# A change to a kernel

A Trainium2 kernel in raw Bass. Each change is traced through the code before it is run; then its result is given, and at the end why.

## The inputs

From the reference program:

~~~python
kernel_name = 'mk_xattn_ffn_d2_seqx_r8_52d185'
~~~

The reference program's inputs, by name, type and shape:

~~~text
x: float32 [4, 256, 256]
ctx_512: float32 [4, 256, 64]
mask_SxS2_bk1: bool [256, 256]
mask_BxS2_bf0: bool [4, 256]
L0_xattn_Wq: float32 [2048, 256]
L0_xattn_w_kc_q: float32 [16, 128, 192]
L0_xattn_w_kc_kv: float32 [16, 128, 64]
L0_xattn_W_qr: float32 [16, 192, 64]
L0_xattn_W_kr: float32 [16, 64, 64]
L0_xattn_Wo: float32 [256, 2048]
L0_ffn_w_fc: float32 [1024, 256]
L0_ffn_w_proj: float32 [256, 1024]
L1_xattn_Wq: float32 [64, 64]
L1_xattn_bq: float32 [64]
L1_xattn_Wk: float32 [64, 64]
L1_xattn_bk: float32 [64]
L1_ffn_w_router: float32 [256]
L1_ffn_b_router: float32 []
L1_ffn_norm1_w: float32 [256]
L1_ffn_wv: float32 [256, 256]
L1_ffn_bv: float32 [256]
L1_ffn_wo: float32 [256, 256]
L1_ffn_norm2_w: float32 [256]
L1_ffn_w_gate: float32 [256, 704]
L1_ffn_w_up: float32 [256, 704]
L1_ffn_w_down: float32 [704, 256]
~~~

## The kernel

This version passes the check below. Parts that the changes do not touch are left out, as marked.

~~~python
from contextlib import ExitStack
import concourse.bass as bass
from concourse import mybir
ALU = mybir.AluOpType
ACT = mybir.ActivationFunctionType
AX = mybir.AxisListType.X
F32 = mybir.dt.float32
F32R = mybir.dt.float32r
BF16 = mybir.dt.bfloat16
U16 = mybir.dt.uint16
U8 = mybir.dt.uint8
ABSMAX = bass.bass_isa.ReduceOp.absmax
P = 128
B, S, D = 4, 256, 256
TOK = B * S
NT = TOK // P
DK = D // P
H, K, DC, DCQ, R = 16, 128, 64, 192, 64
PAIRS = H // 2
RT = 2 * DCQ // P
CH = 512
FF0 = 4 * D
FT0 = FF0 // P
FF1 = 704
FT1 = -(-FF1 // P)
# ... lines 26 to 66 stand in the diff
W8_PIECES = 2 * DK * FF0 // PIECE
C_WQ = 0
# ... lines 69 to 75 left out
A_ID = 0
# ... lines 77 to 79 left out
B_CQ = 0
# ... lines 81 to 84 left out
def build(nc, x, ctx_t, ctx_n, blob, const_a, const_b, wq1_t, wk1_t, attn_mask, key_mask,
          w_fc_t, w_proj_t, small, w_router, wv_t, wo, w_gate, w_up, w_down, out):
    with ExitStack() as ctx:
        def sb(name, shape, dt=F32):
            return ctx.enter_context(nc.sbuf_tensor(name, shape, dt))
# ... lines 90 to 96 left out
        ktmp = sb("ktmp", [P, TOK])
        weights_only = ctx.enter_context(ExitStack())
# ... lines 99 to 105 stand in the diff
        wfc8 = sb("wfc8", [P, DK, FF0], BF16)
        wpr8 = sb("wpr8", [P, FT0, D], BF16)
# ... lines 108 to 125 left out
        pad = sb("pad", [P, P])[:]
        ones = sb("ones", [P, P])[:]
        wcol = sb("wcol", [P, 1])
        wdiag = sb("wdiag", [P, 2])
        ws = sb("ws", [P, 2])
        wsi = sb("wsi", [P, 2])
        wsi20 = sb("wsi20", [P, 2])
# ... lines 133 to 138 left out
        wd = sb("wd", [P, FT1, D])
        wd_high = sb("wd_high", [P, FT1, D], F32R)
        wd_rest = sb("wd_rest", [P, FT1, D], F32R)
        with ExitStack() as loop_only:
            def part(name, shape, dt=F32R):
# ... lines 144 to 150 stand in the diff
            w1 = [[part(f"w1_{j}_{i}", [P, DK, 2 * DCQ]) for i in range(2)] for j in range(2)]
            wqk = [part(f"wqk_{j}", [P, 2 * P], F32) for j in range(2)]
            uT = [part(f"uT_{j}", [P, CH], F32) for j in range(2)]
# ... lines 154 to 159 stand in the diff
        tail_all = sb("tail_all", [P, 2 * 2 * RT * CH])
        qk1 = sb("qk1", [P, NT, S])
        mbias = sb("mbias", [P, NT, S])
# ... lines 163 to 184 left out
        wst = xn[:].rearrange("p t d -> p (t d)")
        wst2 = ctxT[:].rearrange("p a t -> p (a t)")
# ... lines 187 to 192 left out
        hm = [bf_m[:, 0, :], bf_m[:, 1, :], prob[0][:].rearrange("p a s -> p (a s)").bitcast(BF16)]
        wg = blobs[:, 0:DK * FF1].rearrange("p (a b) -> p a b", a=DK)
        wu = blobs[:, DK * FF1:2 * DK * FF1].rearrange("p (a b) -> p a b", a=DK)
        wvo = cb[:, 0:DK * D].rearrange("p (a b) -> p a b", a=DK)
# ... lines 197 to 206 stand in the diff
        d_id, d_first, shift_ready = sem("d_id"), sem("d_first"), sem("shift_ready")
        ones_ready = sem("ones_ready")
        d_blob = [sem(f"d_blob{i}") for i in range(NBLOB)]
        d_wqk1, d_fc, d_pr, d_ffn1, d_wvo, d_out = (sem(n) for n in
# ... lines 211 to 216 left out
        turned_copied = sem("turned_copied")
        qk_ready, qk_copied = sem("qk_ready"), sem("qk_copied")
        kv_turned, kv_ready, kva_ready = (sem(n) for n in ("kv_turned", "kv_ready", "kva_ready"))
        prep_ready, w1_high, w1_parts = sem("prep_ready"), sem("w1_high"), sem("w1_parts")
        wqk_ready = sem("wqk_ready")
        wkvo_ready = sem("wkvo_ready")
        turned_high = sem("turned_high")
        rot_ready, joined = sem("rot_ready"), sem("joined")
        ctx1_here, q_ready = sem("ctx1_here"), sem("q_ready")
        u_ready, u_copied = sem("u_ready"), sem("u_copied")
        scores_ready, max_ready, probs_ready = sem("scores_ready"), sem("max_ready"), sem("probs_ready")
        probsT_ready, probsT_copied = sem("probsT_ready"), sem("probsT_copied")
        sum_turned, normed, pv_ready, cT_copied = sem("sum_turned"), sem("normed"), sem("pv_ready"), sem("cT_copied")
        attn_ready, x1_ready = sem("attn_ready"), sem("x1_ready")
        wmax_ready, wmax_turned, wdiag_ready = sem("wmax_ready"), sem("wmax_turned"), sem("wdiag_ready")
        wmax_here, wscale_ready, wcast_ready, w8_ready = (sem(n) for n in
# ... lines 233 to 256 left out
        wd_rounded, wd_low, down_taken = sem("wd_rounded"), sem("wd_low"), sem("down_taken")
        ident = ca[:, A_ID:A_ID + P]
        cosq = cb[:, B_CQ:B_CQ + RT * S].rearrange("p (r s) -> p r s", r=RT)
# ... lines 260 to 262 left out
        def w1_parts_of(w, i, folded):
            heads = folded[:, 0:2 * DCQ].rearrange("p (h u n) -> p h u n", h=2, u=2)
            shared = w[:, i, 2 * P:3 * P].rearrange("p (u h n) -> p h u n", u=2, h=2)
            return ((w[:, i, 0:2 * P].rearrange("p (h u n) -> p h u n", h=2, u=2), heads[:, :, :, 0:DC]),
                    (shared, heads[:, :, :, DC:HALF]))
        def w8_piece(j):
            half, lo = j // (W8_PIECES // 2), j % (W8_PIECES // 2) * PIECE
            dst = (wfc8, wpr8)[half][:].rearrange("p a b -> p (a b)")
# ... lines 271 to 277 stand in the diff
            return h_rows[:, t, :]
        def atbuf(t):
# ... lines 280 to 300 left out
        wd_parts = ((slice(0, P), slice(0, WD_CUT[0])), (slice(0, P), slice(WD_CUT[0], WD_CUT[1])),
# ... lines 302 to 304 left out
        def _(sp):
# ... lines 306 to 314 left out
            sp.dma_start(wb[1], blob[1]).then_inc(d_blob[1], 16)
            sp.dma_start(sm[:], small).then_inc(d_small, 16)
            sp.wait_ge(turned, 4)
            sp.dma_start(wst.rearrange("p (k f) -> p k f", k=DK),
                         w_fc_t.rearrange("(k p) f -> p k f", p=P)).then_inc(d_fc, 16)
            sp.wait_ge(kv_ready, 1)
            sp.dma_start(wst2.rearrange("p (k f) -> p k f", k=FT0),
                         w_proj_t.rearrange("(k p) f -> p k f", p=P)).then_inc(d_pr, 16)
            for f in range(NBLOB, PAIRS):
                sp.wait_ge(prep_ready, PREPS * (f - NBLOB + 1))
                sp.dma_start(wb[f % NBLOB], blob[f]).then_inc(d_blob[f % NBLOB], 16)
                if f == NBLOB:
                    blocks = FF1 // P
                    sp.dma_start(wd[:, 0:blocks, :],
                                 w_down[0:blocks * P, :].rearrange("(k p) f -> p k f", p=P)).then_inc(d_ffn1, 16)
                    sp.dma_start(wd[0:FF1 - blocks * P, blocks, :], w_down[blocks * P:FF1, :]).then_inc(d_ffn1, 16)
# ... lines 331 to 337 stand in the diff
            sp.dma_start(mA[:], attn_mask.rearrange("(a p) s -> p a s", p=P)).then_inc(d_mask, 16)
            sp.dma_start(mK[:].rearrange("p b s -> p (b s)"),
                         key_mask.rearrange("(o b) s -> o (b s)", o=1).to_broadcast([P, TOK])).then_inc(d_mask, 16)
            sp.dma_start(wvs[:], wv_t.rearrange("(k p) f -> p k f", p=P)).then_inc(d_wvo, 16)
            sp.dma_start(wos[:], wo.rearrange("(k p) f -> p k f", p=P)).then_inc(d_wvo, 16)
            sp.dma_start(wr[:], w_router.rearrange("(o d) -> o d", o=1).to_broadcast([P, D])).then_inc(d_router, 16)
            out_v = out.rearrange("(t p) d -> p t d", p=P)
            for t in range(NT):
                sp.wait_ge(y_ready, t + 1)
                sp.dma_start(out_v[:, t, :], qk1[:, t, :]).then_inc(d_out, 16)
            sp.wait_ge(d_out, 16 * NT)
        @block.gpsimd
        def _(pool):
            steps = [0]
            def in_order(ins):
                steps[0] += 1
                ins.then_inc(pool_step, 1)
                pool.wait_ge(pool_step, steps[0])
# ... lines 356 to 363 left out
            def join(n, r):
                pool.wait_ge(rot_ready, RT * n + r + 1)
                low, up, rz = rots(n)
                if r == 2:
                    pool.tensor_tensor(rz[:, 0, :], rz[:, 0, :], rz[:, 1, :], ALU.add).then_inc(joined, 1)
                else:
                    pool.tensor_tensor(low[:, r, :], low[:, r, :], up[:, r, :], ALU.add).then_inc(joined, 1)
            def norm_probs(n):
                pool.wait_ge(sum_turned, n + 1)
                p = prob[n % PROBS]
                pool.tensor_tensor(p[:], p[:], rinv[:, n % PROBS, :].unsqueeze(2).to_broadcast([P, 2, S]),
                                   ALU.mult).then_inc(normed, 1)
# ... lines 376 to 392 left out
            pool.tensor_tensor(kv_rows, kv_rows, kt.rearrange("p b a d -> p (b a) d"), ALU.add).then_inc(kva_ready, 1)
            join(0, 0)
            join(0, 1)
            join(0, 2)
# ... lines 397 to 408 stand in the diff
                in_order(pool.memset(bvb[:, k, :], 1.0))
                ins = pool.tensor_scalar(bvb[:, k, :], bvb[:, k, :], sm[:, M_BV + k:M_BV + k + 1], None, ALU.mult)
# ... lines 411 to 462 left out
        def _(act):
# ... lines 464 to 467 left out
            def fold_copy(f, i):
                pW = fold_bank(f, i)
                act.wait_ge(prep_ready, PREPS * f + i + 1)
                if i < 2:
                    for to, src in w1_parts_of(w1[f % 2][0], i, pW):
                        ins = act.copy(to, src)
                    ins.then_inc(w1_high, 1)
                elif i == 2:
                    act.copy(wqk[f % 2][:], pW[:, 0:2 * P]).then_inc(wqk_ready, 1)
                else:
                    act.copy(wkvo[:, f, :], pW[:, 0:D]).then_inc(wkvo_ready, 1)
# ... lines 479 to 482 left out
            for t in range(4, NT):
                act.activation(xn[:, t, :], xs[:, t, :], ACT.Identity, bias=negmean[:, t:t + 1],
                               scale=rstd[:, t:t + 1]).then_inc(norm_ready, 1)
            fold_copy(0, 2)
            turned_copy(2, xnT[0], turned_high, (2, 3))
# ... lines 488 to 494 stand in the diff
            for i in range(2):
                act.wait_ge(kv_turned, i + 1)
                act.copy(ktmp[:, i * CH:(i + 1) * CH], bank[i][:]).then_inc(kv_ready, 1)
            fold_copy(1, 1)
# ... lines 499 to 549 stand in the diff
                else:
                    act.wait_ge(v_first, 1)
                act.activation(steps_x[:, t, :], xn[:, t, :], ACT.Abs, scale=2.0 ** 20).then_inc(m_ready, 1)
            def round_gate(i):
                act.wait_ge(d_gate, 32)
                w, cols = wgu_parts[i]
                act.copy(wgu_high[:, :, cols], w).then_inc(wgu_rounded, 1)
            def qk_copy(b):
                act.wait_ge(qk_ready, 4 + b + 1)
                act.activation(qk1[:, 2 * b:2 * b + 2, :].rearrange("p a s -> p (a s)"), bank[QK_BANK[b]][:], ACT.Copy,
                               scale=float(HK1) ** -0.5).then_inc(qk_copied, 1)
            def x8T_copies(c):
                act.wait_ge(x8T_ready, c + 1)
                for k in range(DK):
                    act.copy(x8T[:, k, c * CH:(c + 1) * CH],
                             bank[4 + 2 * c + k][:].bitcast(BF16)[:, 0:CH]).then_inc(x8T_copied, 1)
# ... lines 566 to 574 left out
            for i in range(2):
                for c in range(2):
                    n = 2 * i + c
                    act.wait_ge(qk_ready, n + 1)
                    act.activation(proj1[:, i, c * CH:(c + 1) * CH], bank[4 + n][0:HK1, :], ACT.Identity,
                                   bias=sm[0:HK1, M_BQ + i:M_BQ + i + 1]).then_inc(qk_copied, 1)
# ... lines 581 to 691 left out
        def _(dve):
            steps = [0]
            def in_order(ins):
                steps[0] += 1
                ins.then_inc(dve_step, 1)
                dve.wait_ge(dve_step, steps[0])
# ... lines 698 to 713 left out
            def w1_low(f, i):
                dve.wait_ge(w1_high, 2 * f + i + 1)
                for (to, src), (high, _) in zip(w1_parts_of(w1[f % 2][1], i, fold_bank(f, i)),
                                                w1_parts_of(w1[f % 2][0], i, fold_bank(f, i))):
                    ins = dve.tensor_tensor(to, src, high.bitcast(F32), ALU.subtract)
                ins.then_inc(w1_parts, 1)
            def turned_low(i):
                dst = (i % 2, slice((i // 2) * CH, (i // 2 + 1) * CH))
                dve.wait_ge(turned_high, i + 1)
                dve.tensor_tensor(xnT[1][:, dst[0], dst[1]], bank[4 + i][:], xnT[0][:, dst[0], dst[1]].bitcast(F32),
                                  ALU.subtract).then_inc(turned_copied, 1)
            def tokens(ap):
# ... lines 726 to 734 stand in the diff
                    dve.wait_ge(u_ready, 2 * (n - 2) + 1)
                if r < 2 and n:
# ... lines 737 to 748 stand in the diff
                    ins = dve.bn_stats(stats[:, t, :], xs[:, t, :])
# ... lines 750 to 773 left out
            dve.tensor_copy(ident16[:], ident).then_inc(ident16_ready, 1)
            def x1_tiles(i):
                t = 2 * i
                dve.wait_ge(attn_ready, i + 1)
                dve.tensor_tensor(xs[:, t:t + 2, :].rearrange("p t d -> p (t d)"), bank[OUT_BANK[i]][:],
                                  xs[:, t:t + 2, :].rearrange("p t d -> p (t d)"), ALU.add).then_inc(x1_ready, 1)
                dve.wait_ge(x1_ready, i + 1)
                for a in range(2):
                    dve.bn_stats(stats[:, t + a, :], xs[:, t + a, :])
                dve.tensor_reduce(spread[:, 0, t:t + 2], xs[:, t:t + 2, :], AX, ALU.max)
                return dve.tensor_reduce(spread[:, 1, t:t + 2], xs[:, t:t + 2, :], AX, ALU.min)
            def wd_part(i):
                p, k = wd_parts[i]
# ... lines 787 to 842 stand in the diff
            dve.wait_ge(attn_ready, B)
            dve.tensor_tensor(xs[:, NT - 2:NT, :].rearrange("p t d -> p (t d)"), bank[OUT_BANK[B - 1]][:],
                              xs[:, NT - 2:NT, :].rearrange("p t d -> p (t d)"), ALU.add).then_inc(x1_ready, 1)
            dve.wait_ge(x1_ready, B)
# ... lines 847 to 1119 left out
        def _(pe):
# ... lines 1121 to 1132 left out
            def prep(f, i):
                if f == 0 and i == 0:
                    pe.wait_ge(d_first, 16)
# ... lines 1136 to 1149 stand in the diff
                        ins = pe.matmul(o[:, h, :, :], w_view(f, C_WQ, D)[:, h, i * P:(i + 1) * P],
                                        w_view(f, C_KCQ, DCQ)[:, h, :].rearrange("p (u n) -> p u n", u=2),
                                        start=True, stop=True)
                elif i == 2:
                    blob_f = wb[f % NBLOB]
                    for r, (lo, hi) in enumerate(((0, DC), (DC, P), (0, P))):
                        at = 0 if r < 2 else P
                        ins = pe.matmul(pW[:, at + lo:at + hi], blob_f[:, C_QR + r * P:C_QR + (r + 1) * P],
                                        blob_f[:, C_KR + lo:C_KR + hi], start=True, stop=True)
                else:
                    for h in range(2):
                        ins = pe.matmul(pW[h * DC:(h + 1) * DC, 0:D], w_view(f, C_KCKV, DC)[:, h, :],
                                        w_view(f, C_WO, D)[:, h, :], start=True, stop=True)
                ins.then_inc(prep_ready, 1)
            def turn_keys():
                pe.wait_ge(kva_ready, 1)
                pe.wait_ge(rot_ready, 2)
# ... lines 1167 to 1172 left out
            def latent_q(m):
                f, c, r = m // QSTEPS, m % QSTEPS // RT, m % RT
                if m % QSTEPS == 0:
# ... lines 1176 to 1183 stand in the diff
                    ins = product(q_bank(m)[:], [w[:, k, r * P:(r + 1) * P] for w in w1[f % 2]],
                                  [w[:, k, c * CH:(c + 1) * CH] for w in xnT], k == 0, k == DK - 1)
                ins.then_inc(q_ready, 1)
            def latent_u(n, shared):
                f = n // 2
                low, _, rz = rots(n)
                pe.wait_ge(joined, RT * n + 2 + shared)
                if shared:
                    pe.matmul(pu[:], wqk[f % 2][:, P:2 * P], rz[:, 0, :], start=False, stop=True).then_inc(u_ready, 1)
                    return
# ... lines 1194 to 1258 stand in the diff
            pe.wait_ge(ones_ready, 1)
            for _ in range(WARM):
                pe.matmul(bank[7][:, 0:P], ones, ones, start=True, stop=True)
            prep(0, 0)
# ... lines 1263 to 1272 left out
            for m in range(RT, QSTEPS):
                latent_q(m)
            turn_keys()
            prep(1, 1)
            latent_u(0, 0)
# ... lines 1278 to 1320 stand in the diff
                for _ in range(n):
                    pe.matmul(bank[spare][:], ident16[:], wfc8[:, 0, 0:CH], start=True, stop=True)
            def turn_largest(n):
                pe.wait_ge(pad_ready, n)
                pe.transpose(bank[n - 1][:, 0:P], pad, ident).then_inc(turned_max, 1)
            def largest_everywhere(n, w):
                pe.wait_ge(cast_ready, n)
                pe.matmul(bank[n + 1][:, 0:w], ones, cast[:, 0:w], start=True, stop=True).then_inc(everywhere, 1)
# ... lines 1329 to 1555 left out
~~~

## The check

Each version is built for the chip and then run in the instruction-level simulator with its race detector on. The run must end, and the outputs must be finite and agree with the reference within bounds. A version can fail by a data race, a semaphore race, a deadlock, NaN or inf, wrong values, a read of memory that it has not written, or a refusal by the build. The simulator fills memory that was never written with NaN and refuses most reads of bytes that still belong to an earlier tile.

## Change 1, to the kernel above

~~~diff
--- before.py
+++ after.py
@@ -26,41 +26,31 @@
 HK1 = 64
 FP8_MAX = 448.0
 MASKED = -1.5e38
-NUNIT = 2 * B
-SLOTS = 12
 OUT_BANK = (0, 7, 2, 1)
-AHEAD = 4
 PREPS = 4
 WARM = 24
-PROBS = 3
+UNITS = 4
+PROBS = UNITS
+SCORE_BANK = (1, 3, 5, 6)
 QK_BANK = (0, 2, 4, 5)
 GATE_PAIR = (0, 1, 3, 2, 0, 1, 1, 0, 1, 0, 1, 0)
 GATED_FIRST = (0, 0, 0, 0, 1, 2, 6, 5, 7, 8, 9, 10)
 WD_CUT = (3, FT1 - 1, FT1)
-WD_STEPS = (0, 4, 8)
-ROUND_AT = 5 * SLOTS + 2
+WD_ROUNDS = (8, 9, 10)
 DOWN_BANK = (4, 5, 0, 1, 4, 5, 6, 7)
 QSTEPS = 2 * RT
 ALLQ = PAIRS * QSTEPS
 GROUPS = 2 * PAIRS
-STEP = SLOTS // 2
-UNIT_AT = {0: 0, 1: 1, 3: 2, 4: 3}
-TURN_AFTER = 3
-CONTEXT_AT = 17
-LAST = STEP * (GROUPS - 1) + CONTEXT_AT + 3
-LAST_PAIR = SLOTS * PAIRS
-PREP_AT = (1, 5, 7, 11)
-SCALE_AT = LAST_PAIR - SLOTS + 3
-CAST_AT = LAST_PAIR - 1
-def unit_at(s):
-    n, k = s // STEP - 2, UNIT_AT.get(s % STEP)
-    return 4 * n + k if k is not None and 0 <= n < GROUPS else None
-def batch_at(s):
-    n, late = divmod(s - CONTEXT_AT, STEP // 2)
-    return n if late == 0 and 0 <= n < B * PAIRS else None
-def last_pair_at(s):
-    n, late = divmod(s - LAST_PAIR - 7, STEP // 2)
-    return n if late == 0 and 0 <= n < B else None
+SCALE_ROUND = GROUPS - 4
+QUIET = GROUPS - 2
+def folds_at(g):
+    p = g // 2 + 2
+    if p >= PAIRS:
+        return (None, None)
+    return ((p, 0), (p, 1)) if g % 2 == 0 else ((p, 2), None)
+def late_fold_at(g):
+    p = g // 2 + 1
+    return p if g % 2 == 0 and 2 <= p < PAIRS else None
 HALF = DCQ // 2
 Q_BANK = (0, 1, 3, 4, 5, 6)
 PIECE = 512
@@ -99,7 +89,7 @@
         blobs = weights_only.enter_context(nc.sbuf_tensor("blobs", [P, NBLOB * BLOB], F32, side="right"))
         wb = [blobs[:, i * BLOB:(i + 1) * BLOB] for i in range(NBLOB)]
         prob = [sb("prob_0", [P, 2, S])]
-        negmax = sb("negmax", [P, 2, 2])
+        negmax = sb("negmax", [P, UNITS, 2])
         rsum = sb("rsum", [P, PROBS, 2])
         rinv = sb("rinv", [P, PROBS, 2])
         sm = sb("sm", [P, CM])
@@ -144,7 +134,7 @@
                 return loop_only.enter_context(nc.sbuf_tensor(name, shape, dt))
             cT = part("cT", [P, PAIRS, TOK], F32)
             wkvo = part("wkvo", [P, PAIRS, D], F32)
-            prob += [part(f"prob_{i}", [P, 2, S], F32) for i in range(1, PROBS)]
+            prob += [part(f"prob_{i}", [P, 2, S], F32) for i in range(1, PROBS - 1)]
             probT = [part(f"probT_{i}", [P, 2, S], F32) for i in range(2)]
             kva = part("kva", [P, NT, DC], F32)
             xnT = [part(f"xnT{i}", [P, DK, TOK]) for i in range(2)]
@@ -154,6 +144,8 @@
             rot_low = [part(f"rot_low{j}", [P, 2, CH], F32) for j in range(2)]
             rot_up = part("rot_up", [P, 2, CH], F32)
             rot_z = [part(f"rot_z{j}", [P, 2, CH], F32) for j in range(2)]
+            prob += [part(f"prob_{PROBS - 1}", [P, 2, S], F32)]
+            probT += [part(f"probT_{i}", [P, 2, S], F32) for i in range(2, UNITS)]
         ctxn = prob[PROBS - 1][:].rearrange("p a s -> p (a s)").rearrange("p (t d) -> p t d", t=NT)
         wgu_high = sb("wgu_high", [P, DK, 2 * FF1], F32R)
         wgu_rest = sb("wgu_rest", [P, DK, 2 * FF1], F32R)
@@ -197,10 +189,12 @@
         bvo = cb[:, DK * D:(DK + 1) * D]
         bvb = cb[:, (DK + 1) * D:(DK + 1) * D + DK * P].rearrange("p (a b) -> p a b", a=DK)
         bank = [ctx.enter_context(nc.psum_tensor(f"bank{i}", [P, 512], F32)) for i in range(8)]
-        pq, pu, pT, pW = bank[0], bank[2], bank[4], bank[7]
-        pS, pV = [bank[1], bank[3]], [bank[5], bank[6]]
+        pq, pu, pT = [bank[0], bank[7]], bank[2], bank[4]
+        pS, pV, last_pV = [bank[i] for i in SCORE_BANK], bank[4], [bank[5], bank[6]]
         def fold_bank(f, i):
-            return bank[i] if f == 0 and i < 3 else pW
+            if f < 2:
+                return bank[i] if f == 0 and i < 3 else bank[7]
+            return pu if i < 3 else pT
         d_x, d_ca, d_cb, d_ctx, d_small, d_mask = (sem(n) for n in
                                                     ("d_x", "d_ca", "d_cb", "d_ctx", "d_small", "d_mask"))
         d_router, d_x2 = sem("d_router"), sem("d_x2")
@@ -271,7 +265,7 @@
             return half, (wst, wst2)[half][:, lo:lo + PIECE], dst[:, lo:lo + PIECE], \
                 bf_m[:].rearrange("p a t -> p (a t)")[:, j % 4 * PIECE:(j % 4 + 1) * PIECE]
         def q_bank(m):
-            return bank[Q_BANK[m]] if m < QSTEPS else pq
+            return bank[Q_BANK[m]] if m < QSTEPS else pq[m % 2]
         def rots(n):
             return rot_low[n % 2][:], rot_up[:], rot_z[n % 2][:]
         def hbuf(t):
@@ -331,7 +325,7 @@
             sp.wait_ge(prep_ready, PREPS * PAIRS)
             sp.dma_start(wg, w_gate.rearrange("(k p) f -> p k f", p=P)).then_inc(d_gate, 16)
             sp.dma_start(wu, w_up.rearrange("(k p) f -> p k f", p=P)).then_inc(d_gate, 16)
-            sp.wait_ge(scores_ready, NUNIT * PAIRS)
+            sp.wait_ge(scores_ready, UNITS * GROUPS)
             sp.dma_start(ctx1[:], ctx_t).then_inc(ctx1_here, 16)
             sp.dma_start(wqk1[:, 0, :], wq1_t).then_inc(d_wqk1, 16)
             sp.dma_start(wqk1[:, 1, :], wk1_t).then_inc(d_wqk1, 16)
@@ -397,12 +391,17 @@
             join(1, 0)
             join(1, 1)
             join(1, 2)
-            for s in range(SLOTS, LAST + 1):
-                m = s // 2
-                if unit_at(s - 1) is not None:
-                    norm_probs(unit_at(s - 1))
-                if s % 2 == 1 and m < ALLQ:
-                    join(m // RT, m % RT)
+            for g in range(GROUPS):
+                n = g + 2
+                norm_probs(UNITS * g)
+                norm_probs(UNITS * g + 1)
+                if n < GROUPS:
+                    join(n, 0)
+                norm_probs(UNITS * g + 2)
+                norm_probs(UNITS * g + 3)
+                if n < GROUPS:
+                    join(n, 1)
+                    join(n, 2)
             pool.wait_ge(d_small, 16)
             pool.wait_ge(rot_ready, ALLQ)
             for k in range(DK):
@@ -488,7 +487,7 @@
             def u_copy(n):
                 act.wait_ge(u_ready, 2 * (n + 1))
                 if n >= 2:
-                    act.wait_ge(scores_ready, NUNIT // 2 * (n - 1))
+                    act.wait_ge(scores_ready, UNITS * (n - 1))
                 act.copy(uT[n % 2][:], pu[:]).then_inc(u_copied, 1)
             fold_copy(0, 3)
             fold_copy(1, 0)
@@ -499,51 +498,91 @@
             u_copy(0)
             fold_copy(1, 2)
             fold_copy(1, 3)
-            for s in range(SLOTS, LAST + 1):
-                m, f, slot = s // 2, s // SLOTS, s % SLOTS
-                if slot == 0 and 2 <= f < PAIRS:
-                    fold_copy(f, 3)
-                if slot == PREP_AT[1] + 1 and f + 1 < PAIRS:
-                    fold_copy(f + 1, 1)
-                n = unit_at(s - TURN_AFTER - 1)
-                if n is not None:
-                    act.wait_ge(probsT_ready, n + 1)
-                    if n >= 2:
-                        act.wait_ge(pv_ready, n // 2)
-                    act.copy(probT[n % 2][:].rearrange("p a s -> p (a s)"), pT[:]).then_inc(probsT_copied, 1)
-                n = unit_at(s)
-                if n is not None:
-                    act.wait_ge(max_ready, n + 1)
-                    if n >= PROBS:
-                        act.wait_ge(probsT_ready, n - PROBS + 1)
-                    elif n == PROBS - 1:
-                        act.wait_ge(kva_ready, 1)
-                    for st in range(2):
-                        ins = act.activation(prob[n % PROBS][:, st, :], pS[n % 2][:, st * S:(st + 1) * S], ACT.Exp,
-                                             bias=negmax[:, n % 2, st:st + 1],
-                                             accum_out=rsum[:, n % PROBS, st:st + 1])
-                    ins.then_inc(probs_ready, 1)
-                if s % 2 == 1 and m % RT == 1 and m // RT - 1 < GROUPS:
-                    u_copy(m // RT - 1)
-                if slot - 1 in (PREP_AT[0], PREP_AT[2]) and f + 1 < PAIRS:
-                    fold_copy(f + 1, PREP_AT.index(slot - 1))
-                n = batch_at(s)
-                if n is not None:
-                    g, b = n // B, n % B
-                    act.wait_ge(pv_ready, n + 1)
-                    act.copy(cT[:, g, b * S:(b + 1) * S], pV[b % 2][:, 0:S]).then_inc(cT_copied, 1)
-                if s - ROUND_AT in WD_STEPS:
-                    act.wait_ge(d_ffn1, 32)
-                    p, k = wd_parts[WD_STEPS.index(s - ROUND_AT)]
-                    act.copy(wd_high[p, k, :], wd[p, k, :]).then_inc(wd_rounded, 1)
-                if 0 <= s - CAST_AT < W8_PIECES:
-                    j = s - CAST_AT
-                    half, src, _, step = w8_piece(j)
-                    act.wait_ge(wscale_ready, 1)
-                    if j >= 4:
-                        act.wait_ge(w8_ready, j - 3)
-                    act.activation(step, src, ACT.Abs, scale=wsi20[:, half:half + 1])
-                    act.activation(src, src, ACT.Copy, scale=wsi[:, half:half + 1]).then_inc(wcast_ready, 1)
+            def exponentials(n):
+                act.wait_ge(max_ready, n + 1)
+                if n >= PROBS:
+                    act.wait_ge(probsT_ready, n - PROBS + 1)
+                elif n == PROBS - 1:
+                    act.wait_ge(kva_ready, 1)
+                for st in range(2):
+                    ins = act.activation(prob[n % PROBS][:, st, :], pS[n % UNITS][:, st * S:(st + 1) * S], ACT.Exp,
+                                         bias=negmax[:, n % UNITS, st:st + 1],
+                                         accum_out=rsum[:, n % PROBS, st:st + 1])
+                ins.then_inc(probs_ready, 1)
+            def turned_probs(n):
+                act.wait_ge(probsT_ready, n + 1)
+                if n >= UNITS:
+                    act.wait_ge(pv_ready, n // UNITS)
+                act.copy(probT[n % UNITS][:].rearrange("p a s -> p (a s)"), pT[:]).then_inc(probsT_copied, 1)
+            def context_copy(g):
+                act.wait_ge(pv_ready, g + 1)
+                act.copy(cT[:, g // 2, g % 2 * CH:(g % 2 + 1) * CH], pV[:]).then_inc(cT_copied, 1)
+            def last_context_copy(a):
+                act.wait_ge(pv_ready, GROUPS + a)
+                at = CH + a * S
+                act.copy(cT[:, PAIRS - 1, at:at + S], last_pV[a][:, 0:S]).then_inc(cT_copied, 1)
+            def wd_round(i):
+                act.wait_ge(d_ffn1, 32)
+                p, k = wd_parts[i]
+                act.copy(wd_high[p, k, :], wd[p, k, :]).then_inc(wd_rounded, 1)
+            def w8_cast(j):
+                half, src, _, step = w8_piece(j)
+                act.wait_ge(wscale_ready, 1)
+                if j >= 4:
+                    act.wait_ge(w8_ready, j - 3)
+                act.activation(step, src, ACT.Abs, scale=wsi20[:, half:half + 1])
+                act.activation(src, src, ACT.Copy, scale=wsi[:, half:half + 1]).then_inc(wcast_ready, 1)
+            for g in range(QUIET):
+                n = UNITS * g
+                if g:
+                    context_copy(g - 1)
+                if late_fold_at(g) is not None:
+                    fold_copy(late_fold_at(g), 3)
+                exponentials(n)
+                exponentials(n + 1)
+                exponentials(n + 2)
+                u_copy(g + 1)
+                turned_probs(n)
+                exponentials(n + 3)
+                first, second = folds_at(g)
+                if first is not None:
+                    fold_copy(*first)
+                turned_probs(n + 1)
+                turned_probs(n + 2)
+                if second is not None:
+                    fold_copy(*second)
+                turned_probs(n + 3)
+                if g in WD_ROUNDS:
+                    wd_round(WD_ROUNDS.index(g))
+            n = UNITS * QUIET
+            context_copy(QUIET - 1)
+            exponentials(n)
+            exponentials(n + 1)
+            w8_cast(0)
+            exponentials(n + 2)
+            u_copy(QUIET + 1)
+            turned_probs(n)
+            exponentials(n + 3)
+            w8_cast(1)
+            turned_probs(n + 1)
+            w8_cast(2)
+            turned_probs(n + 2)
+            w8_cast(3)
+            turned_probs(n + 3)
+            for j in range(4, W8_PIECES):
+                w8_cast(j)
+            n = UNITS * (QUIET + 1)
+            context_copy(QUIET)
+            exponentials(n)
+            exponentials(n + 1)
+            exponentials(n + 2)
+            turned_probs(n)
+            exponentials(n + 3)
+            turned_probs(n + 1)
+            turned_probs(n + 2)
+            turned_probs(n + 3)
+            last_context_copy(0)
+            last_context_copy(1)
             def step_size(t):
                 if t:
                     act.wait_ge(v_ready, t)
@@ -726,9 +765,12 @@
                 return ap.rearrange("p (b s) -> p b s", b=2)
             def angles(tab, r, lo=0, hi=P):
                 return tab[lo:hi, r, :].unsqueeze(1).to_broadcast([hi - lo, 2, S])
-            def rope(m):
+            def rope_parts(m):
                 n, r = m // RT, m % RT
                 low, up, rz = rots(n)
+                return (low[:, r, :], up[:, r, :]) if r < 2 else (rz[:, 0, :], rz[:, 1, :])
+            def rope_straight(m):
+                n, r = m // RT, m % RT
                 dve.wait_ge(q_ready, m + 1)
                 src = q_bank(m)
                 if r == 0 and n >= 2:
@@ -737,12 +779,16 @@
                     dve.wait_ge(joined, RT * (n - 1) + r + 1)
                 if r == 2 and n >= 2:
                     dve.wait_ge(u_ready, 2 * (n - 1))
-                straight, crossed = (low[:, r, :], up[:, r, :]) if r < 2 else (rz[:, 0, :], rz[:, 1, :])
-                dve.tensor_tensor(tokens(straight), tokens(src[:]), angles(cosq, r), ALU.mult)
+                dve.tensor_tensor(tokens(rope_parts(m)[0]), tokens(src[:]), angles(cosq, r), ALU.mult)
+            def rope_crossed(m):
+                r, src, crossed = m % RT, q_bank(m), rope_parts(m)[1]
                 for lo, to in ((0, DC), (DC, 0)):
                     ins = dve.tensor_tensor(tokens(crossed[to:to + DC, :]), tokens(src[lo:lo + DC, :]),
                                             angles(sinq, r, lo, lo + DC), ALU.mult)
                 ins.then_inc(rot_ready, 1)
+            def rope(m):
+                rope_straight(m)
+                rope_crossed(m)
             for i in range(2):
                 dve.wait_ge((d_x, d_x2)[i], 16)
                 for t in range(4 * i, 4 * i + 4):
@@ -787,56 +833,84 @@
                 dve.wait_ge(wd_rounded, i + 1)
                 dve.tensor_tensor(wd_rest[p, k, :], wd[p, k, :], wd_high[p, k, :].bitcast(F32),
                                   ALU.subtract).then_inc(wd_low, 1)
-            for s in range(SLOTS, LAST + 1):
-                m, f, slot = s // 2, s // SLOTS, s % SLOTS
-                if unit_at(s) is not None and unit_at(s) % 2 == 0:
-                    for n in (unit_at(s), unit_at(s) + 1):
-                        dve.wait_ge(scores_ready, n + 1)
-                        if n >= 2:
-                            dve.wait_ge(probs_ready, n - 1)
-                        dve.tensor_reduce(negmax[:, n % 2, :], pS[n % 2][:].rearrange("p (a s) -> p a s", a=2), AX,
-                                          ALU.max, negate=True).then_inc(max_ready, 1)
-                n = unit_at(s - 1)
-                if n is not None:
-                    dve.wait_ge(probs_ready, n + 1)
-                    dve.reciprocal(rinv[:, n % PROBS, :], rsum[:, n % PROBS, :]).then_inc(sum_turned, 1)
-                if f + 1 < PAIRS and slot == PREP_AT[1] + 1:
-                    w1_low(f + 1, 1)
-                if s % 2 == 0 and m < ALLQ:
-                    rope(m)
-                if f + 1 < PAIRS and slot == PREP_AT[0] + 2:
-                    w1_low(f + 1, 0)
-                if f == 1 and slot == 9:
-                    dve.wait_ge(d_fc, 16)
+            def largest_score(n):
+                dve.wait_ge(scores_ready, n + 1)
+                if n >= UNITS:
+                    dve.wait_ge(probs_ready, n - UNITS + 1)
+                dve.tensor_reduce(negmax[:, n % UNITS, :], pS[n % UNITS][:].rearrange("p (a s) -> p a s", a=2), AX,
+                                  ALU.max, negate=True).then_inc(max_ready, 1)
+            def inverse_sum(n):
+                dve.wait_ge(probs_ready, n + 1)
+                dve.reciprocal(rinv[:, n % PROBS, :], rsum[:, n % PROBS, :]).then_inc(sum_turned, 1)
+            def weight_largest(i):
+                dve.wait_ge((d_fc, d_pr)[i], 16)
+                if i == 0:
                     dve.wait_ge(kva_ready, 1)
-                    dve.tensor_reduce(pad[:, 0:1], wst, AX, ALU.max, apply_absolute_value=True)\
-                        .then_inc(wmax_ready, 1)
-                if f == 2 and slot == 3:
-                    dve.wait_ge(d_pr, 16)
-                    dve.tensor_reduce(pad[:, 1:2], wst2, AX, ALU.max, apply_absolute_value=True)\
-                        .then_inc(wmax_ready, 1)
-                if s == SCALE_AT + 1:
+                dve.tensor_reduce(pad[:, i:i + 1], (wst, wst2)[i], AX, ALU.max, apply_absolute_value=True)\
+                    .then_inc(wmax_ready, 1)
+            def w8_round(j):
+                _, src, dst, step = w8_piece(j)
+                dve.wait_ge(wcast_ready, j + 1)
+                in_order(dve.scalar_tensor_tensor(out=src, in0=step, scalar=1.5 * 2.0 ** 14, in1=src,
+                                                  op0=ALU.max, op1=ALU.subtract))
+                dve.scalar_tensor_tensor(out=dst, in0=step, scalar=1.5 * 2.0 ** 14, in1=src,
+                                         op0=ALU.max, op1=ALU.subtract).then_inc(w8_ready, 1)
+            for g in range(QUIET):
+                n, m = UNITS * g, RT * (g + 2)
+                first, second = folds_at(g)
+                largest_score(n)
+                largest_score(n + 1)
+                largest_score(n + 2)
+                inverse_sum(n)
+                rope_straight(m)
+                inverse_sum(n + 1)
+                rope_crossed(m)
+                largest_score(n + 3)
+                inverse_sum(n + 2)
+                rope_straight(m + 1)
+                inverse_sum(n + 3)
+                rope_crossed(m + 1)
+                if first is not None and first[1] < 2:
+                    w1_low(*first)
+                if g == SCALE_ROUND:
                     dve.wait_ge(wmax_turned, 1)
-                    in_order(dve.tensor_reduce(wcol[:], pW[:, 0:P], AX, ALU.max))
+                    in_order(dve.tensor_reduce(wcol[:], pu[:, 0:P], AX, ALU.max))
                     dve.tensor_scalar(wdiag[:], ident[:, 0:2], wcol[:], None, ALU.mult).then_inc(wdiag_ready, 1)
-                if s == SCALE_AT + 4:
+                rope(m + 2)
+                if second is not None:
+                    w1_low(*second)
+                if g in (1, 2):
+                    weight_largest(g - 1)
+                if g in WD_ROUNDS:
+                    wd_part(WD_ROUNDS.index(g))
+                if g == SCALE_ROUND:
                     dve.wait_ge(wmax_here, 1)
-                    in_order(dve.tensor_scalar(ws[:], pW[:, P:P + 2], 1.0 / FP8_MAX, 1e-6, ALU.mult, ALU.max))
+                    in_order(dve.tensor_scalar(ws[:], pu[:, P:P + 2], 1.0 / FP8_MAX, 1e-6, ALU.mult, ALU.max))
                     in_order(dve.reciprocal(wsi[:], ws[:]))
                     dve.tensor_scalar(wsi20[:], wsi[:], 2.0 ** 20, None, ALU.mult).then_inc(wscale_ready, 1)
-                if 0 <= s - CAST_AT - 1 < W8_PIECES:
-                    j = s - CAST_AT - 1
-                    _, src, dst, step = w8_piece(j)
-                    dve.wait_ge(wcast_ready, j + 1)
-                    in_order(dve.scalar_tensor_tensor(out=src, in0=step, scalar=1.5 * 2.0 ** 14, in1=src,
-                                                      op0=ALU.max, op1=ALU.subtract))
-                    dve.scalar_tensor_tensor(out=dst, in0=step, scalar=1.5 * 2.0 ** 14, in1=src,
-                                             op0=ALU.max, op1=ALU.subtract).then_inc(w8_ready, 1)
-                if s - ROUND_AT - 1 in WD_STEPS:
-                    wd_part(WD_STEPS.index(s - ROUND_AT - 1))
-                i = last_pair_at(s - 2)
-                if i is not None:
-                    ins = x1_tiles(i)
+            n = UNITS * QUIET
+            largest_score(n)
+            largest_score(n + 1)
+            largest_score(n + 2)
+            inverse_sum(n)
+            largest_score(n + 3)
+            inverse_sum(n + 1)
+            w8_round(0)
+            inverse_sum(n + 2)
+            inverse_sum(n + 3)
+            for j in range(1, W8_PIECES):
+                w8_round(j)
+            n = UNITS * (QUIET + 1)
+            largest_score(n)
+            largest_score(n + 1)
+            largest_score(n + 2)
+            inverse_sum(n)
+            largest_score(n + 3)
+            inverse_sum(n + 1)
+            inverse_sum(n + 2)
+            inverse_sum(n + 3)
+            x1_tiles(0)
+            x1_tiles(1)
             in_order(x1_tiles(B - 2))
             for t in range(NT - 2):
                 dve.bn_aggr(mv[:, t, :], stats[:, t, :])
@@ -1136,14 +1210,25 @@
                 elif i == 0 or f == 0 and i == 2:
                     pe.wait_ge(d_blob[f % NBLOB], 16 * (f // NBLOB + 1))
                 pW = fold_bank(f, i)
-                if i == 0 and f:
-                    pe.wait_ge(wkvo_ready, f)
-                elif i in (1, 2) and f:
-                    pe.wait_ge(w1_parts, 2 * f + i)
-                elif i == 3 and f:
+                if f == 0:
+                    if i == 3:
+                        pe.wait_ge(turned_copied, 4)
+                elif i == 0:
+                    if f == 1:
+                        pe.wait_ge(wkvo_ready, 1)
+                    else:
+                        pe.wait_ge(u_copied, 2 * f - 2)
+                elif i == 1:
+                    pe.wait_ge(w1_parts, 2 * f + 1)
+                elif i == 2:
+                    if f == 1:
+                        pe.wait_ge(w1_parts, 2 * f + 2)
+                    else:
+                        pe.wait_ge(u_copied, 2 * f - 1)
+                elif f == 1:
                     pe.wait_ge(wqk_ready, f + 1)
-                elif i == 3:
-                    pe.wait_ge(turned_copied, 4)
+                else:
+                    pe.wait_ge(cT_copied, 2 * f - 2)
                 if i < 2:
                     o = pW[:, 0:2 * DCQ].rearrange("p (h u n) -> p h u n", h=2, u=2)
                     for h in range(2):
@@ -1176,8 +1261,10 @@
                     pe.wait_ge(w1_parts, 2 * f + 2)
                 if m in (0, RT):
                     pe.wait_ge(turned_copied, 2 * c + 2)
-                if m > QSTEPS:
-                    pe.wait_ge(rot_ready, m)
+                if m > QSTEPS + 1:
+                    pe.wait_ge(rot_ready, m - 1)
+                elif m == QSTEPS + 1:
+                    pe.wait_ge(wkvo_ready, 2)
                 elif m == QSTEPS:
                     pe.wait_ge(kv_ready, 1)
                 for k in range(DK):
@@ -1194,65 +1281,83 @@
                 pe.wait_ge(wqk_ready, f + 1)
                 if n:
                     pe.wait_ge(u_copied, n)
+                if 3 <= n < GROUPS - 2:
+                    if n % 2:
+                        pe.wait_ge(wqk_ready, n // 2 + 2)
+                    else:
+                        pe.wait_ge(w1_parts, n + 4)
+                elif n == GROUPS - 2:
+                    pe.wait_ge(wscale_ready, 1)
                 for h in range(2):
                     ins = pe.matmul(pu[h * DC:(h + 1) * DC, :], wqk[f % 2][:, h * DC:(h + 1) * DC], low[:, h, :],
                                     start=True, stop=False)
                 ins.then_inc(u_ready, 1)
-            def scores(n):
-                g, b = n // NUNIT, n % NUNIT // 2
-                pe.wait_ge(u_copied, 2 * g + b // 2 + 1)
-                if n:
-                    pe.wait_ge(probs_ready, n)
+            def scores(g, a):
+                b = (2 * g + a) % B
+                pe.wait_ge(u_copied, g + 1)
+                if g:
+                    pe.wait_ge(probs_ready, UNITS * (g - 1) + 2 * a + 2)
                 else:
-                    pe.wait_ge(rot_ready, 4)
+                    pe.wait_ge(rot_ready, QSTEPS)
                 for st in range(2):
-                    at = (b % 2) * S + st * P
+                    at = a * S + st * P
                     for h in range(2):
                         lo, hi = h * DC, (h + 1) * DC
-                        ins = pe.matmul(pS[h][:, st * S:(st + 1) * S], uT[b // 2][lo:hi, at:at + P],
+                        ins = pe.matmul(pS[2 * a + h][:, st * S:(st + 1) * S], uT[g % 2][lo:hi, at:at + P],
                                         ktmp[lo:hi, b * S:(b + 1) * S], start=True, stop=True)
                         if st == 1:
                             ins.then_inc(scores_ready, 1)
             def turn_probs(n):
+                g = n // UNITS
                 pe.wait_ge(normed, n + 1)
                 if n:
                     pe.wait_ge(probsT_copied, n)
                 else:
                     pe.wait_ge(rot_ready, QSTEPS)
+                if n % UNITS == 0:
+                    if g:
+                        pe.wait_ge(cT_copied, g)
+                    if late_fold_at(g) is not None:
+                        pe.wait_ge(wkvo_ready, late_fold_at(g) + 1)
                 for lt in range(2):
                     for st in range(2):
                         ins = pe.transpose(pT[:, lt * S + st * P:lt * S + (st + 1) * P],
                                            prob[n % PROBS][:, st, lt * P:(lt + 1) * P], ident)
                 ins.then_inc(probsT_ready, 1)
-            def context(n):
-                b = n % B
-                pe.wait_ge(probsT_copied, 2 * n + 2)
-                if n >= 2:
-                    pe.wait_ge(cT_copied, n - 1)
+            def context_of(g, a, o):
+                b = (2 * g + a) % B
+                pe.wait_ge(probsT_copied, UNITS * g + 2 * a + 2)
                 for lt in range(2):
                     for h in range(2):
-                        ins = pe.matmul(pV[b % 2][h * DC:(h + 1) * DC, 0:S], kva[:, 2 * b + lt, :], probT[h][:, lt, :],
+                        ins = pe.matmul(o[h * DC:(h + 1) * DC, :], kva[:, 2 * b + lt, :], probT[2 * a + h][:, lt, :],
                                         start=(lt == 0), stop=(lt == 1))
-                ins.then_inc(pv_ready, 1)
+                return ins
+            def contexts(g):
+                if g == 0:
+                    pe.wait_ge(kva_ready, 1)
+                context_of(g, 0, pV[:, 0:S])
+                context_of(g, 1, pV[:, S:2 * S]).then_inc(pv_ready, 1)
+            def last_contexts():
+                pe.wait_ge(probs_ready, UNITS * GROUPS)
+                for a in range(2):
+                    context_of(GROUPS - 1, a, last_pV[a][:, 0:S]).then_inc(pv_ready, 1)
             def project(t, f):
                 return pe.matmul(bank[OUT_BANK[t // 2]][:, t % 2 * D:(t % 2 + 1) * D], cT[:, f, t * P:(t + 1) * P],
                                  wkvo[:, f, :], start=(f == 0 and t % 2 == 0), stop=(f == PAIRS - 1 and t % 2 == 1))
             def project_ahead(n):
                 t, f = n // (PAIRS - 1), n % (PAIRS - 1)
                 if f == 0:
-                    pe.wait_ge(cT_copied, B * (PAIRS - 1) + t // 2 + 1 - B)
+                    pe.wait_ge(cT_copied, 2 * (PAIRS - 1) - 1 + t // B)
                 if n == 0:
                     pe.wait_ge(rot_ready, ALLQ)
                     pe.wait_ge(wkvo_ready, PAIRS)
-                if f == 0 and t == 2:
-                    pe.wait_ge(wscale_ready, 1)
                 if f == 0 and t == 4:
                     pe.wait_ge(u_copied, GROUPS)
                 if f == 0 and t == 6:
-                    pe.wait_ge(probs_ready, NUNIT * PAIRS - 1)
+                    pe.wait_ge(probs_ready, UNITS * (GROUPS - 1) + 1)
                 project(t, f)
             def project_last(i):
-                pe.wait_ge(cT_copied, B * (PAIRS - 1) + i + 1)
+                pe.wait_ge(cT_copied, 2 * PAIRS - 1 + max(i - 1, 0))
                 for t in (2 * i, 2 * i + 1):
                     ins = project(t, PAIRS - 1)
                 ins.then_inc(attn_ready, 1)
@@ -1278,43 +1383,70 @@
             latent_u(0, 1)
             prep(1, 2)
             prep(1, 3)
-            for s in range(SLOTS, LAST + 1):
-                m, f, slot = s // 2, s // SLOTS, s % SLOTS
-                if unit_at(s) is not None and unit_at(s) % 2 == 0:
-                    if unit_at(s) == 0:
-                        pe.wait_ge(kv_ready, 2)
-                    scores(unit_at(s))
-                if s % 2 == 0 and m < ALLQ:
-                    latent_q(m)
-                if s % 2 == 1 and m // RT - 1 < GROUPS:
-                    n = m // RT - 1
-                    if m % RT < 2:
-                        latent_u(n, m % RT)
-                if slot in PREP_AT and f + 1 < PAIRS:
-                    prep(f + 1, PREP_AT.index(slot))
-                if s == SCALE_AT:
+            def small_tiles(g):
+                if g:
+                    contexts(g - 1)
+                if g + 1 < GROUPS:
+                    latent_u(g + 1, 0)
+                if late_fold_at(g) is not None:
+                    prep(late_fold_at(g), 3)
+                if g == 0:
+                    pe.wait_ge(kv_ready, 2)
+                scores(g, 0)
+                scores(g, 1)
+            def ahead(lo, hi):
+                for n in range(lo, hi):
+                    project_ahead(n)
+            for g in range(QUIET):
+                n, m = UNITS * g, RT * (g + 2)
+                first, second = folds_at(g)
+                small_tiles(g)
+                latent_q(m)
+                latent_u(g + 1, 1)
+                latent_q(m + 1)
+                turn_probs(n)
+                if first is not None:
+                    prep(*first)
+                if g == SCALE_ROUND:
                     pe.wait_ge(wmax_ready, 2)
-                    pe.wait_ge(wkvo_ready, PAIRS)
-                    pe.transpose(pW[:, 0:P], pad, ident).then_inc(wmax_turned, 1)
-                if s == SCALE_AT + 3:
+                    pe.wait_ge(u_copied, g + 2)
+                    pe.transpose(pu[:, 0:P], pad, ident).then_inc(wmax_turned, 1)
+                turn_probs(n + 1)
+                latent_q(m + 2)
+                turn_probs(n + 2)
+                if second is not None:
+                    prep(*second)
+                if g == SCALE_ROUND:
                     pe.wait_ge(wdiag_ready, 1)
-                    pe.matmul(pW[:, P:P + 2], ones, wdiag[:], start=True, stop=True).then_inc(wmax_here, 1)
-                if s >= LAST_PAIR:
-                    for n in range(AHEAD * (s - LAST_PAIR), AHEAD * (s - LAST_PAIR + 1)):
-                        if n < 6 * (PAIRS - 1):
-                            project_ahead(n)
-                if s > LAST - AHEAD:
-                    for n in range(AHEAD * (s - LAST + AHEAD - 1), AHEAD * (s - LAST + AHEAD)):
-                        if n < 2 * (PAIRS - 1):
-                            project_ahead(6 * (PAIRS - 1) + n)
-                if last_pair_at(s) is not None:
-                    project_last(last_pair_at(s))
-                if batch_at(s) is not None:
-                    if batch_at(s) == 0:
-                        pe.wait_ge(kva_ready, 1)
-                    context(batch_at(s))
-                if unit_at(s - TURN_AFTER) is not None:
-                    turn_probs(unit_at(s - TURN_AFTER))
+                    pe.matmul(pu[:, P:P + 2], ones, wdiag[:], start=True, stop=True).then_inc(wmax_here, 1)
+                turn_probs(n + 3)
+            n = UNITS * QUIET
+            small_tiles(QUIET)
+            latent_u(QUIET + 1, 1)
+            ahead(0, 4)
+            turn_probs(n)
+            ahead(4, 8)
+            turn_probs(n + 1)
+            ahead(8, 12)
+            turn_probs(n + 2)
+            ahead(12, 16)
+            turn_probs(n + 3)
+            ahead(16, 34)
+            n = UNITS * (QUIET + 1)
+            small_tiles(QUIET + 1)
+            ahead(34, 42)
+            turn_probs(n)
+            ahead(42, 44)
+            turn_probs(n + 1)
+            project_last(0)
+            turn_probs(n + 2)
+            ahead(44, 46)
+            turn_probs(n + 3)
+            project_last(1)
+            last_contexts()
+            ahead(46, 50)
+            project_last(2)
+            ahead(50, NT * (PAIRS - 1))
             project_last(B - 1)
             pe.wait_ge(x1_ready, B)
             def keep_busy(n, spare):
~~~

### Trace

1. The hunks, in order.
- Constants: the slot schedule becomes 16 rounds (GROUPS = 16, QUIET = 14, SCALE_ROUND = 12). UNITS = PROBS = 4, and `folds_at` and `late_fold_at` are new.
- SBUF: `negmax`, `rsum` and `rinv` grow. `prob_3`, `probT_2` and `probT_3` are added after `rot_z`, and `ctxn` moves to `prob_3`.
- PSUM: `pq` is banks 0 and 7, `pu` bank 2, `pT` and `pV` both bank 4, `pS` banks 1, 3, 5, 6, `last_pV` banks 5 and 6. Folds of pairs 2..7 go to `pu` (i < 3) or `pT` (i = 3).
- SP: the wait becomes `UNITS * GROUPS`.
- Pool: norms and joins run per round.
- ACT: exponentials, probability copies, context copies, folds and casts run per round.
- DVE: `rope` splits in two; maxima, inverse sums, `w1_low` and weight rounding run per round.
- PE: new waits in `prep`, `latent_q`, `latent_u`, `scores`, `turn_probs`, contexts and projections, with a new main loop.

2. Space and the SP wait. The loop tensors grow by three 2 KiB tiles at their end, so earlier loop addresses keep their order. The total is not printable, because lines 163 to 184 are left out. `UNITS * GROUPS` = 64, and the old `NUNIT * PAIRS` was 8 * 8 = 64. `ctxn` was `prob[2]` and is `prob[3]`; exponential n = 3 is the first other writer and takes `act.wait_ge(kva_ready, 1)`.

3. Fold order and counts. Round 0 gives (2,0),(2,1), round 1 gives (2,2), and round 2 gives late (2,3), then (3,0),(3,1). Round 10 gives (7,0),(7,1), round 11 (7,2), round 12 late (7,3). PE issues them in this order, so `prep_ready` reaches 9, 10, 11, 12, 13 as `PREPS * f + i + 1` expects. ACT follows the same order, so `w1_high` counts match. The counting holds.

4. Does the score path hold? `scores(g, a)` waits `probs_ready >= 4(g-1)+2a+2`. For g = 1, a = 0 that is 2, which means units 0 and 1 have been read from banks 1 and 3. For a = 1 it is 4, covering banks 5 and 6. For g = 0, `rot_ready >= 6` clears the first query products from these banks. `negmax` slot n % 4 is rewritten after `probs_ready >= n-3`. `uT[g%2]` is rewritten after `scores_ready >= 4(n-1)`; for n = 2 that is 4, all of round 0. These close.

5. Does bank 4 serve `pT`, `pV` and fold 3 safely? `contexts(0)` ends its waits at `probsT_copied >= 4`, so all four turned units have left bank 4. In round 1 `turn_probs(4)` waits `cT_copied >= 1`. In round 2 `prep(2, 3)` waits `cT_copied >= 2f-2` = 2, so `contexts(1)` has been copied out; `turn_probs(8)` then waits `wkvo_ready >= 3`. At g = 12, `prep(7, 3)` waits 12, the copy of context group 11. Closed by those lines.

6. Do the two `pq` banks alternate safely? `latent_q(6)` uses bank 0. `latent_q(7)` uses bank 7 after `wkvo_ready >= 2`, the copy of fold (1,3) there. `latent_q(8)` waits `rot_ready >= 7`, which means rope 6 has read bank 0. m = 47 waits 46, so rope 45 is done. Closed.

7. Writes to `pu` by folds. `prep(2, 0)` waits `u_copied >= 2`, u of group 1 copied in round 0. `prep(2, 1)` waits `w1_parts >= 5`, after `w1_low(2, 0)`. `prep(2, 2)` waits `u_copied >= 3`. These protect a fold from what came before it.

8. The reverse direction: what protects the fold from the next u? `latent_u(g + 1, 0)` in `small_tiles(g)` writes `pu` with `start=True`. The new guard is `if 3 <= n < GROUPS - 2`. For n = 3 (g = 2) the previous round's fold was (2,2), and `wqk_ready >= 3//2 + 2` = 3 matches pair 2. For n = 4 (g = 3) the previous folds were (3,0),(3,1), and `w1_parts >= 8` covers `w1_low(3, 1)`. For n = 13 (g = 12) the fold was (7,2), and `wqk_ready >= 8` matches. n = 14 has `wscale_ready`.

9. And n = 2 (g = 1)? The last fold of round 0 is `prep(2, 1)`, which writes `fold_bank(2, 1)` = `pu`, bank 2. By the pattern, `w1_parts >= 6` would be needed, but 2 lies outside the range. Can another wait close it? The readers are `fold_copy(2, 1)` on ACT and `w1_low(2, 1)` on DVE, which reads `fold_bank(f, i)` as `src`.
- Between `prep(2, 1)` and `latent_u(2, 0)` PE issues `turn_probs(3)` (`normed >= 4`, `probsT_copied >= 3`) and `contexts(0)` (`kva_ready`, `probsT_copied >= 4`).
- `latent_u(2, 0)` itself waits `joined >= 8`, `wqk_ready >= 2` and `u_copied >= 2`.

10. Each wait against the DVE stream of round 0. Its order is `inverse_sum(3)`, `rope_crossed(7)`, `w1_low(2, 0)`, `rope(8)`, `w1_low(2, 1)`.
- `normed >= 4` needs `inverse_sum(3)`.
- `joined >= 8` is `join(2, 1)`, which needs `rot_ready >= 8`, that is `rope_crossed(7)`.
- `probsT_copied >= 4` comes from ACT's `turned_probs(3)`, issued after `fold_copy(2, 1)`; the Trainium skill's TensorE page calls ACT a strict FIFO queue, so the ACT reader is at best covered.
- `u_copied >= 2` comes before the folds on ACT.
None needs `w1_low(2, 1)`. `latent_q(12)`, which waits `w1_parts >= 6`, is in round 2, too late.

11. Consequence: PE may overwrite bank 2 while, or before, DVE subtracts from it. The Trainium skill's PSUM page says the hardware does not arbitrate a TensorE write against a VectorE read in one bank and quadrant, but raises a collision. The `u` output covers all four quadrants and columns 0 to 511; the fold occupies columns 0 to 383 of the same quadrants, so bytes overlap too.

12. Remaining places. The scale transpose at g = 12 waits `u_copied >= 14`, u of group 13, before writing `pu`. `last_contexts` waits `probs_ready >= 64` before banks 5 and 6. `project_ahead` at t = 4 waits `u_copied >= 16` for bank 2, and at t = 6 waits `probs_ready >= 61` for bank 1. No deadlock appears: `prep(2, 1)` needs `w1_low(2, 0)`, which needs `w1_high` from the earlier fold and, ahead of it on DVE, maxima, inverse sums and ropes already fed.

13. Weighing: the missing order at n = 2 exists on every schedule, in round 1, early in the run. An unseen space limit is a smaller concern. The overwritten data could also give wrong values, but the race detector meets the unordered bank 2 accesses first. The forecast is a data race between `latent_u(2, 0)` on PE and `w1_low(2, 1)` on DVE.

Verdict before the run: it fails with a data race (chance of passing: 5 in 100).

### Result

The version failed with a data race.

~~~text
PsumBankConflict: PSUM bank conflict (core 0): Activation READ(bank4) and the earlier PE WRITE(bank4) both use PSUM bank 4, partitions 0-31, and nothing orders them: the earlier instruction is PE instruction #163 and engine Activation is only synchronized with PE instructions through #162.
Prior Instruction I-2806 :  PE Matmult wait:S[probsT_copied]>=2 out=[dt.float32@bank4_set:[[512, 64], [1, 256]]] in=[dt.float32@probT_0_set:[[512, 128], [1, 256]], dt.float32@kva_set:[[512, 128], [1, 64]]] start_tensor_calc=True stop_tensor_calc=False tile_size=(128, 64) tile_position=(0, 0) 
Current Instruction I-503 : ACT TensorCopy wait:S[probsT_ready]>=4 out=[dt.float32@probT_3_set:[[512, 128], [1, 512]]] in=[dt.float32@bank4_set:[[512, 128], [1, 512]]]  update:S[probsT_copied]++1
~~~

## Trying a fix

The PE write waits `probsT_copied >= 2`: `context_of(0, 0, pV[:, 0:S])`, whose wait is `UNITS * g + 2 * a + 2`. The ACT read waits `probsT_ready >= 4` and fills `probT_3`: `turned_probs(3)`. The change made `pT` and `pV` one bank, 4. After `turn_probs(3)`, PE may start the context once two units are copied, while ACT still has units 2 and 3 to read there; only a = 1 waits for 4. Step 5 took that later wait for the first. A repair must order all four copies before the first context write; one wait in `contexts` does so and spares `last_contexts`, which uses banks 5 and 6. The same kind of gap, at n = 2 in `latent_u` on bank 2 (steps 9 and 10), is mended by starting the range at 2.

~~~diff
--- before.py
+++ after.py
@@ -1282,5 +1282,5 @@
                 if n:
                     pe.wait_ge(u_copied, n)
-                if 3 <= n < GROUPS - 2:
+                if 2 <= n < GROUPS - 2:
                     if n % 2:
                         pe.wait_ge(wqk_ready, n // 2 + 2)
@@ -1334,4 +1334,5 @@
                 return ins
             def contexts(g):
+                pe.wait_ge(probsT_copied, UNITS * (g + 1))
                 if g == 0:
                     pe.wait_ge(kva_ready, 1)
~~~

The new wait asks for 4(g+1) copies, all of which ACT makes before `context_copy(g)`, so bank 4 is free and no cycle arises. For n = 2 the range gives `w1_parts >= 6`, reached by `w1_low(2, 1)` at the end of DVE's round 0, whose product and fold PE has already issued. Neither edit moves a count or uses space. The remaining risk is a hidden fault, perhaps where the added tiles share addresses with left-out later tensors; a pass is likely. Chance of passing: 79 in 100.

The patched version passed the check.

The run confirms that the printed conflict is gone and that the build and values hold; it was not run on a chip. The patch cures the fault: the first context half can no longer start before `turned_probs(3)` has read bank 4. "ACT still has units 2 and 3 to read there" is false: `turn_probs(3)` waited for three copies, so only unit 3 remained. The wait inside `context_of` is now redundant for `contexts`. The `2 <= n` hunk was not tested alone.

## Why change 1 failed

The rule that decides comes from the message: a write to a PSUM bank must be ordered after another engine's last read of the old result in the same bank and quadrant, and the Trainium skill's PSUM page agrees. Before the change contexts went to banks 5 and 6, apart from `pT`, so their wait on `probsT_copied` had only to cover the `probT` tiles they read. The fault is also one on a chip: where the two accesses overlap in time it raises a collision instead of arbitrating, and colliding reads mostly return wrong data.

The trace in hindsight. The cause was wrong: the trace blamed `latent_u(2, 0)` against `w1_low(2, 1)`, whereas the message names PE and ACT in bank 4. Step 5 met the deciding place and closed it falsely: "`contexts(0)` ends its waits at `probsT_copied >= 4`, so all four turned units have left bank 4". Step 13's "the race detector meets the unordered bank 2 accesses first" is false, because bank 4 was reported and `contexts(0)` precedes `latent_u(2, 0)` on PE. The gap of steps 9 and 10 is likely genuine, but no run shows it alone: the patched version has `2 <= n`, giving `w1_parts >= 6`. Step 2's unseen space total is settled: the version was built.

To carry over. When a change lets two results share one PSUM bank, check the wait before the first write of the new result, not the last, against the final read of the old one.
